# A change to a kernel

A Trainium2 kernel in Tile for eight cores. Each change is traced through the code before it is run; then its result is given, and at the end why.

## The inputs

From the reference program:

~~~python
kernel_name = 'mk_recurrent_d2_jaxref_r8_05c400'
~~~

The reference program's inputs, by name, type and shape, before any split over the cores:

~~~text
L0_attn_X: bfloat16 [4, 1024, 128]
L0_attn_W_qkv: bfloat16 [128, 3072]
L0_attn_W_out: bfloat16 [1024, 128]
L0_ffn_router_w: bfloat16 [8, 128]
L0_ffn_w_fc: bfloat16 [8, 512, 128]
L0_ffn_w_proj: bfloat16 [8, 128, 512]
L0_ffn_shared_fc: bfloat16 [512, 128]
L0_ffn_shared_proj: bfloat16 [128, 512]
L1_attn_dt: bfloat16 [64]
L1_attn_A: bfloat16 [64]
L1_attn_Bmat: bfloat16 [128, 64]
L1_attn_C: bfloat16 [64, 128]
L1_attn_D: bfloat16 [128]
L1_attn_norm_w: bfloat16 [128]
L1_ffn_w_gate: bfloat16 [352, 128]
L1_ffn_w_up: bfloat16 [352, 128]
L1_ffn_w_down: bfloat16 [128, 352]
~~~

## The kernel

This version passes the check below.

~~~python
import numpy as np
import concourse.bass as bass
from concourse import mybir
from concourse.masks import make_identity
F32 = mybir.dt.float32
F16 = mybir.dt.float16
BF = mybir.dt.bfloat16
U32 = mybir.dt.uint32
AL = mybir.AluOpType
AF = mybir.ActivationFunctionType
AX = mybir.AxisListType
H = 16
def input_shard_spec():
    chip = ("core_a", "core_b", "hbm")
    return {
        "L0_attn_X": (("core_a", "core_b"), None, None),
        "L0_ffn_w_fc": (chip, None, None),
        "L0_ffn_w_proj": (chip, None, None),
    }
def kernel(tc, ins, outs):
    nc = tc.nc
    out = outs[0]
    V, A, P, T, S = nc.vector, nc.scalar, nc.gpsimd, nc.tensor, nc.sync
    msk = np.zeros((8, 64, 1), np.float32)
    msk[1::2] = 1.0
    msk_d = nc.inline_tensor(msk)
    row0 = np.zeros((128, 2), np.float32)
    row0[1:, 0] = 1.0
    row0[0, 1] = 1.0
    row0_d = nc.inline_tensor(row0)
    from contextlib import ExitStack
    es = ExitStack()
    with es:
        cst = es.enter_context(tc.sbuf_pool(name="cst", bufs=1))
        wk = es.enter_context(tc.sbuf_pool(name="wk", bufs=2))
        qk = es.enter_context(tc.sbuf_pool(name="qk", bufs=3))
        ps = es.enter_context(tc.psum_pool(name="ps", bufs=1))
        wm = ExitStack()
        w2 = wm.enter_context(tc.sbuf_pool(name="w2", bufs=2))
        BANK = dict(mp=0, sc=0, tp=2, av=3, big=4, sp=4, up=4, y0=4, tt=5, gu0=6, ss=3, ua=0, ub=1)
        def big():
            return ps.tile([128, 2, 512], F32, name="big", bufs=2, offset=8192)
        def bank(tag, shape, dt, bufs=1):
            return ps.tile(shape, dt, name=tag, bufs=bufs, offset=BANK[tag] * 2048)
        X = ins["L0_attn_X"]
        x_all = cst.tile([128, 8, 128], BF, name="x_all")
        S.dma_start(out=x_all[:].rearrange("p (g i) d -> p g (i d)", i=2), in_=X[0, :, :].rearrange("(g p i) d -> p g (i d)", p=128, i=2))
        wfc = w2.tile([128, 2, 4, 128], BF, name="wfc", bufs=1)
        wpj = w2.tile([128, 2, 512], BF, name="wpj", bufs=1)
        S.dma_start(out=wfc[:, 0], in_=ins["L0_ffn_w_fc"][0, :, :].rearrange("(p c) d -> p c d", c=4))
        S.dma_start(out=wpj[:, 0, :], in_=ins["L0_ffn_w_proj"][0, :, :])
        wqkv = w2.tile([128, 3072], BF, name="wqkv", bufs=1)
        S.dma_start(out=wqkv[:], in_=ins["L0_attn_W_qkv"][:, :])
        r01 = cst.tile([128, 2], F32, name="r01")
        S.dma_start(out=r01[:], in_=row0_d[:, :])
        rw = cst.tile([8, 128], BF, name="rw")
        S.dma_start(out=rw[:], in_=ins["L0_ffn_router_w"][:, :])
        S.dma_start(out=wfc[:, 1], in_=ins["L0_ffn_shared_fc"][:, :].rearrange("(p c) d -> p c d", c=4))
        S.dma_start(out=wpj[:, 1, :], in_=ins["L0_ffn_shared_proj"][:, :])
        wg = cst.tile([128, 2, 3, 128], BF, name="wg")
        wd = cst.tile([128, 352], BF, name="wd")
        wout = cst.tile([128, 8, 128], BF, name="wout")
        sdt = cst.tile([64, 2], BF, name="sdt")
        dtb = cst.tile([128, 64], BF, name="dtb")
        bm = cst.tile([128, 64], BF, name="bm")
        cm = cst.tile([65, 128], BF, name="cm")
        nw = cst.tile([128, 1], BF, name="nw")
        mk = cst.tile([64, 1], F32, name="mk")
        def late_loads():
            for i, n in enumerate(("L1_ffn_w_gate", "L1_ffn_w_up")):
                S.dma_start(out=wg[:, i, 0:2, :], in_=ins[n][0:256, :].rearrange("(c p) d -> p c d", p=128))
                S.dma_start(out=wg[0:96, i, 2, :], in_=ins[n][256:352, :])
            S.dma_start(out=wd[:], in_=ins["L1_ffn_w_down"][:, :])
            S.dma_start(out=wout[:], in_=ins["L0_attn_W_out"][:, :].rearrange("(c p) d -> p c d", p=128))
            S.dma_start(out=sdt[:, 0:1], in_=ins["L1_attn_dt"][:].rearrange("(s o) -> s o", o=1))
            S.dma_start(out=sdt[:, 1:2], in_=ins["L1_attn_A"][:].rearrange("(s o) -> s o", o=1))
            S.dma_start(out=dtb[:], in_=ins["L1_attn_dt"][:].rearrange("(o s) -> o s", o=1).broadcast_to([128, 64]))
            S.dma_start(out=bm[:], in_=ins["L1_attn_Bmat"][:, :])
            S.dma_start(out=cm[0:64, :], in_=ins["L1_attn_C"][:, :])
            S.dma_start(out=cm[64:65, :], in_=ins["L1_attn_D"][:].rearrange("(o d) -> o d", o=1))
            S.dma_start(out=nw[:], in_=ins["L1_attn_norm_w"][:].rearrange("(d o) -> d o", o=1))
            S.dma_start(out=x_own[:], in_=X[0, :, :].rearrange("(t h p) d -> h p t d", h=2, p=128)[bass.ds(half, 1)].rearrange("h p t d -> (h p) t d"))
            S.dma_start(out=mk[:], in_=msk_d[bass.ds(pid, 1), :, :].rearrange("o p k -> (o p) k"))
        pid = nc.partition_id()
        half = pid % 2
        batch = pid // 2
        wz = cst.tile([128, 512], BF, name="wz")
        V.memset(wz[:], 0.0)
        wup = bank("av", [128, 512], F32)
        for i in range(8):
            T.matmul(wup[:], wz[:, 0:128], wz[:], start=True, stop=True)
        eps = cst.tile([128, 2], F32, name="eps")
        V.memset(eps[:, 0:1], 1e-5)
        V.memset(eps[:, 1:2], 1e-11)
        km = cst.tile([128, 1], F32, name="km")
        V.memset(km[:], -1.5 * 2.0**22)
        wu = cst.tile([128, 4], F32, name="wu")
        V.memset(wu[:], 1.0)
        A.activation(wu[:, 1:2], wu[:, 0:1], AF.Sqrt)
        idb = cst.tile([128, 128], BF, name="idb")
        make_identity(nc, idb[:])
        idh = cst.tile([128, 128], F16, name="idh")
        P.tensor_copy(idh[:], idb[:])
        mh = cst.tile([128, 8], F32, name="mh")
        P.memset(mh[:], -0.5)
        def rsqrt(dst, src, eps, n):
            if eps is not None:
                P.tensor_scalar(dst, src, eps, None, AL.add)
                src = dst
            P.tensor_tensor(dst, src, mh[:, 0:n], AL.pow)
        KM = 1.5 * 2.0**22
        def quant(dst, src, nb, tag, wk=wk, floor=1e-12, EA=V, EM=None, ES=V, act=False):
            n = nb * 16
            sv = src.rearrange("p (b k) -> p b k", k=16)
            am = wk.tile([128, nb], F32, name="q_am" + tag)
            V.tensor_reduce(am[:], sv, axis=AX.X, op=AL.max, apply_absolute_value=True)
            sc = wk.tile([128, nb], F32, name="q_sc" + tag)
            V.tensor_scalar(sc[:], am[:], 1.0 / 6.0, floor, AL.mult, AL.max)
            iv = wk.tile([128, nb], F32, name="q_iv" + tag)
            V.reciprocal(iv[:], sc[:])
            a = wk.tile([128, n], F32, name="q_a" + tag)
            av = a[:].rearrange("p (b k) -> p b k", k=16)
            EA.tensor_tensor(av, sv, iv[:].unsqueeze(2).broadcast_to([128, nb, 16]), AL.mult)
            e = wk.tile([128, n], U32, name="q_e" + tag)
            V.tensor_scalar(e[:], a[:].bitcast(U32), 0x7F800000, None, AL.bitwise_and)
            m = wk.tile([128, n], F32, name="q_m" + tag)
            if act:
                A.activation(m[:], e[:].bitcast(F32), AF.Relu, scale=KM, bias=km[:, 0:1])
            else:
                V.tensor_scalar(m[:], e[:].bitcast(F32), 1.0, KM, AL.max, AL.mult)
            t = wk.tile([128, n], F32, name="q_t" + tag)
            if act:
                V.scalar_tensor_tensor(t[:], m[:], KM, a[:], AL.add, AL.add)
                V.scalar_tensor_tensor(t[:], t[:], KM, m[:], AL.subtract, AL.subtract)
            else:
                ES.tensor_tensor(t[:], a[:], m[:], AL.add)
                ES.tensor_tensor(t[:], t[:], m[:], AL.subtract)
            return (EM or EA).tensor_tensor(dst.rearrange("p (b k) -> p b k", k=16), t[:].rearrange("p (b k) -> p b k", k=16), sc[:].unsqueeze(2).broadcast_to([128, nb, 16]), AL.mult)
        def quant2(dst, src, nb, wk):
            n = nb * 16
            tag = "s%d" % nb
            sv = src.rearrange("p (b k) -> p b k", k=16)
            tl = {}
            def one():
                for k in "m", "c", "i":
                    tl[k] = wk.tile([128, nb], F32, name="q_" + k + tag)
                V.tensor_reduce(tl["m"][:], sv, axis=AX.X, op=AL.max, apply_absolute_value=True)
                V.tensor_scalar(tl["c"][:], tl["m"][:], 1.0 / 6.0, 1e-12, AL.mult, AL.max)
                V.reciprocal(tl["i"][:], tl["c"][:])
                tl["a"] = wk.tile([128, n], F32, name="q_a" + tag)
                P.tensor_tensor(tl["a"][:].rearrange("p (b k) -> p b k", k=16), sv, tl["i"][:].unsqueeze(2).broadcast_to([128, nb, 16]), AL.mult)
            def two():
                a = tl["a"]
                e = wk.tile([128, n], U32, name="q_e" + tag)
                V.tensor_scalar(e[:], a[:].bitcast(U32), 0x7F800000, None, AL.bitwise_and)
                m = wk.tile([128, n], F32, name="q_mm" + tag)
                V.tensor_scalar(m[:], e[:].bitcast(F32), 1.0, KM, AL.max, AL.mult)
                P.tensor_tensor(a[:], a[:], m[:], AL.add)
                P.tensor_tensor(a[:], a[:], m[:], AL.subtract)
                P.tensor_tensor(dst.rearrange("p (b k) -> p b k", k=16), a[:].rearrange("p (b k) -> p b k", k=16), tl["c"][:].unsqueeze(2).broadcast_to([128, nb, 16]), AL.mult)
            return one, two
        xn = w2.tile([128, 8, 128], F16, name="xn", bufs=1)
        xnT = cst.tile([128, 8, 128], F16, name="xnT")
        kT = cst.tile([128, 1024], F16, name="kT")
        Vx = cst.tile([128, 8, 16, 65], F16, name="Vx")
        GT = cst.tile([128, 16, 128], F16, name="GT")
        attn = cst.tile([128, 4, 1024], F16, name="attn")
        attnT = cst.tile([128, 4, 8, 128], F16, name="attnT")
        g0 = cst.tile([128, 4, 128], F32, name="g0")
        rT = cst.tile([128, 8], BF, name="rT")
        wgT = cst.tile([128, 2, 352], F16, name="wgT")
        wdT = cst.tile([128, 3, 128], BF, name="wdT")
        V.memset(Vx[:, :, :, 64], 1.0)
        wall = w2.tile([128, 8, 8, 128], BF, name="wall", bufs=1)
        wmine = w2.tile([128, 8, 128], BF, name="wmine", bufs=1)
        wsh = w2.tile([128, 8, 128], BF, name="wsh", bufs=1)
        def turn(k, w):
            tw = big()[:].rearrange("p a b -> p (a b)").bitcast(BF).rearrange("p (c d) -> p c d", d=128)
            for c in range(4):
                T.transpose(tw[:, c, :], wfc[:, k, c, :], idb[:])
            for c in range(4):
                T.transpose(tw[:, 4 + c, :], wpj[:, k, :].rearrange("p (f c) -> p c f", c=4)[:, c, :], idb[:])
            A.copy(w[:, 0:4, :], tw[:, 0:4, :])
            return A.copy(w[:, 4:8, :], tw[:, 4:8, :])
        wv3 = wqkv[:].rearrange("p (h d j) -> p j h d", d=64, j=3)
        gmine = w2.tile([128, 2, 128], F16, name="gmine", bufs=1)
        def g_own():
            wo = w2.tile([128, 2, 128], BF, name="wo", bufs=1)
            P.tensor_copy(wo[:], wqkv[:, bass.ds(pid * 384, 384)].rearrange("p (x j) -> p j x", j=3)[:, 0:2, :])
            tq = bank("tp", [128, 2, 128], BF)
            for j in range(2):
                T.transpose(tq[:, j, :], wo[:, j, :], idb[:])
            wT2 = w2.tile([128, 2, 128], BF, name="wT2", bufs=1)
            A.mul(wT2[:, 0, :], tq[:, 0, :], 0.125)
            A.copy(wT2[:, 1, :], tq[:, 1, :])
            gq = big()
            for z in range(2):
                T.matmul(gq[:, z, 0:128], wT2[z * 64:z * 64 + 64, 0, :], wT2[z * 64:z * 64 + 64, 1, :], start=True, stop=True)
            g00 = wk.tile([128, 2], F32, name="g00")
            V.tensor_copy(g00[:], gq[:, :, 0])
            V.tensor_tensor(gmine[:], gq[:, :, 0:128], g00[:].unsqueeze(2).broadcast_to([128, 2, 128]), AL.subtract)
        turned = turn(0, wmine)
        for hf in range(2):
            mv = wk.tile([128, 4, 2], F32, name="mv%d" % hf)
            st = wk.tile([128, 4, 6], F32, name="st%d" % hf)
            for t in range(4):
                V.bn_stats(st[:, t, :], x_all[:, hf * 4 + t, :])
            for t in range(4):
                V.bn_aggr(mv[:, t, :], st[:, t, :])
            sd = wk.tile([128, 4], F32, name="sd%d" % hf)
            A.activation(sd[:], mv[:, :, 1], AF.Sqrt, bias=eps[:, 0:1])
            rs = wk.tile([128, 4], F32, name="rs%d" % hf)
            V.reciprocal(rs[:], sd[:])
            nm_ = wk.tile([128, 4], F32, name="nm%d" % hf)
            V.scalar_tensor_tensor(nm_[:], mv[:, :, 0], -1.0, rs[:], AL.mult, AL.mult)
            for t in range(4):
                k = hf * 4 + t
                if t < 3:
                    V.tensor_scalar(xn[:, k, :], x_all[:, k, :], mv[:, t, 0:1], rs[:, t:t + 1], AL.subtract, AL.mult)
                else:
                    A.activation(xn[:, k, :], x_all[:, k, :], AF.Identity, scale=rs[:, t:t + 1], bias=nm_[:, t:t + 1])
            tp = bank("mp", [128, 4, 128], F16, 2)
            for t in range(4):
                T.transpose(tp[:, t, :], xn[:, hf * 4 + t, :], idh[:])
            V.tensor_copy(xnT[:, hf * 4:hf * 4 + 4, :], tp[:])
        with tc.issue_after(turned.ins):
            A.activation(wu[:, 2:3], xn[:, 7, 0:1], AF.Exp, scale=0.0)
        xqT = cst.tile([128, 4, 128], F16, name="xqT")
        V.tensor_copy(xqT[:].rearrange("p t (k i) -> p t i k", i=2), xnT[:, :, bass.ds(half * 64, 64)].rearrange("p (t i) k -> p t i k", i=2))
        x_own = cst.tile([128, 4, 128], BF, name="x_own")
        qrhs = xqT[:].rearrange("p t k -> p (t k)")
        tr = bank("tp", [128, 8], BF)
        T.transpose(tr[:], rw[:], idb[0:8, 0:8])
        V.tensor_copy(rT[:], tr[:])
        lg = bank("tp", [128, 4, 8], F32)
        for t in range(4):
            T.matmul(lg[:, t, :], xqT[:, t, :], rT[:], start=True, stop=True)
        l = wk.tile([128, 4, 8], F32, name="l")
        V.tensor_copy(l[:], lg[:])
        lm = wk.tile([128, 4, 8], F32, name="lm")
        for t in range(4):
            V.max(lm[:, t, :], l[:, t, :])
        ld = wk.tile([128, 4, 8], F32, name="ld")
        V.tensor_tensor(ld[:], l[:], lm[:, :, 0:1].broadcast_to([128, 4, 8]), AL.subtract)
        sel = wk.tile([128, 4, 8], F32, name="sel")
        V.tensor_tensor(sel[:], l[:], lm[:, :, 1:2].broadcast_to([128, 4, 8]), AL.is_ge)
        ex = wk.tile([128, 4, 8], F32, name="ex")
        A.activation(ex[:], ld[:], AF.Exp)
        eh = wk.tile([128, 4, 8], F32, name="eh")
        A.activation(eh[:], ld[:], AF.Exp, scale=0.5)
        rr = wk.tile([128, 4, 8], F32, name="rr")
        V.tensor_tensor(rr[:], eh[:], sel[:], AL.mult)
        zs = wk.tile([128, 4], F32, name="zs")
        V.tensor_reduce(zs[:], ex[:], axis=AX.X, op=AL.add)
        V.tensor_tensor(ex[:], ex[:], sel[:], AL.mult)
        z2 = wk.tile([128, 4], F32, name="z2")
        V.tensor_reduce(z2[:], ex[:], axis=AX.X, op=AL.add)
        zf = wk.tile([128, 4], F32, name="zf")
        V.tensor_scalar(zf[:], zs[:], 1e-9, None, AL.mult)
        V.tensor_tensor(z2[:], z2[:], zf[:], AL.max)
        rden = wk.tile([128, 4], F32, name="rden")
        rsqrt(rden[:], z2[:], None, 4)
        rw_ = wk.tile([128, 8, 4], F16, name="rw_")
        V.tensor_tensor(rw_[:].rearrange("p e t -> p t e"), rr[:], rden[:].unsqueeze(2).broadcast_to([128, 4, 8]), AL.mult)
        V.tensor_scalar(kT[:], xnT[:].rearrange("p t k -> p (t k)"), r01[:, 0:1], r01[:, 1:2], AL.mult, AL.add)
        g_own()
        with tc.collective(replica_groups=[list(range(8))], shared_outs=[wall[:], GT[:]], sems=2) as cc:
            i0 = cc.remote_dma_broadcast_einops(wall[:].rearrange("p r c d -> p r (c d)"), wmine[:].rearrange("p c d -> p (c d)"), remote_sem=cc.sems[0], repeat="R p f -> S p R f")
            i1 = cc.remote_dma_broadcast_einops(GT[:].rearrange("p (r z) i -> p r (z i)", z=2), gmine[:].rearrange("p z i -> p (z i)"), remote_sem=cc.sems[1], repeat="R p f -> S p R f")
            cc.wait_inc(cc.sems[0], i0, acquire=[wall[:]])
            cc.wait_inc(cc.sems[1], i1, acquire=[GT[:]])
        turn(1, wsh)
        R = w2.tile([128, 8, 512], F16, name="R", bufs=1)
        rwT = w2.tile([32, 128], F16, name="rwT", bufs=1)
        def rows():
            tr2 = bank("tp", [32, 128], F16)
            T.transpose(tr2[:], rw_[:].rearrange("p e t -> p (e t)"), idh[:])
            V.tensor_copy(rwT[:], tr2[:])
            rd = nc.dram_tensor("rw_rows", (8, 512), F16, kind="Internal")
            S.dma_start(out=rd[:, :].rearrange("e (t p) -> (e t) p", p=128), in_=rwT[:])
            for e0 in range(2, 8, 2):
                last_R = S.dma_start(out=R[:, e0:e0 + 2, :].rearrange("p e k -> p (e k)"), in_=rd[e0:e0 + 2, :].rearrange("(o e) k -> o (e k)", o=1).broadcast_to([128, 1024]))
            with tc.issue_after(last_R.ins):
                late_loads()
        def vproj(t):
            if t % 2 == 0:
                vp = big()
                for n in range(2):
                    T.matmul(vp[:, n, :], xnT[:, t, :], wv3[:, 2, n * 8:(n + 1) * 8, :], start=True, stop=True)
                A.copy(Vx[:, t, :, 0:64], vp[:].rearrange("p n (h d) -> p (n h) d", d=64))
                return
            for n in range(2):
                vp = bank("mp", [128, 512], F32, 2)
                T.matmul(vp[:], xnT[:, t, :], wv3[:, 2, n * 8:(n + 1) * 8, :], start=True, stop=True)
                V.tensor_copy(Vx[:, t, n * 8:(n + 1) * 8, 0:64], vp[:].rearrange("p (h d) -> p h d", d=64))
        qs, nms, avs, pTs = {}, {}, {}, {}
        last_mm = [None]
        HP = H // 2
        def prep_q(s):
            t, hp = divmod(s, HP)
            qp = bank("tp", [128, 256], F32)
            for z in range(2):
                T.matmul(qp[:, z * 128:(z + 1) * 128], GT[:, 2 * hp + z, :], xqT[:, t, :], start=True, stop=True)
            qs[s] = qk.tile([128, 256], F16, name="qh", bufs=7)
            A.copy(qs[s][:], qp[:])
            nms[s] = qk.tile([128, 2], F16, name="nm", bufs=4)
        def maxpass1(s, i):
            m2 = qk.tile([128, 2], F32, name="m2")
            for n in range(2):
                mp = bank("mp", [128, 512], F32, 2)
                T.matmul(mp[:], qs[s][:, i * 128:(i + 1) * 128], kT[:, n * 512:(n + 1) * 512], start=True, stop=True)
                V.tensor_reduce(m2[:, n:n + 1], mp[:], axis=AX.X, op=AL.max)
            V.tensor_reduce(nms[s][:, i:i + 1], m2[:], axis=AX.X, op=AL.max, negate=True)
        def maxpass(s, i):
            mp = big()
            for n in range(2):
                T.matmul(mp[:, n, :], qs[s][:, i * 128:(i + 1) * 128], kT[:, n * 512:(n + 1) * 512], start=True, stop=True)
            return V.tensor_reduce(nms[s][:, i:i + 1], mp[:].rearrange("p n k -> p (n k)"), axis=AX.X, op=AL.max, negate=True)
        def maxfin(s):
            for i in range(2):
                S.dma_start(out=qs[s][0:1, i * 128:(i + 1) * 128], in_=nms[s][:, i:i + 1])
        def score(s, u):
            sc = bank("sc", [128, 2, 256], F32, 2)
            for i in range(2):
                kt = u * 2 + i
                last_mm[0] = T.matmul(sc[:, i, :], kT[:, kt * 128:(kt + 1) * 128], qs[s][:], start=True, stop=True)
            return A.activation(pTs[s][:, u * 2:u * 2 + 2, :], sc[:], AF.Exp)
        def avpass(s, i):
            if i == 0:
                avs[s] = bank("av", [128, 2, 65], F32)
            for kt in range(8):
                T.matmul(avs[s][:, i, :], pTs[s][:, kt, i * 128:(i + 1) * 128], Vx[:, kt, 2 * (s % HP) + i, :], start=(kt == 0), stop=(kt == 7), skip_group_check=True)
        def avfin(s, eng=None):
            t, hp = divmod(s, HP)
            av = avs.pop(s)
            rc = qk.tile([128, 2], F32, name="rc")
            V.reciprocal(rc[:], av[:, :, 64])
            if eng is V or s % 2 == 0:
                V.tensor_tensor(attn[:, t, hp * 128:(hp + 1) * 128].rearrange("p (z d) -> p z d", z=2), av[:, :, 0:64], rc[:].unsqueeze(2).broadcast_to([128, 2, 64]), AL.mult)
            else:
                for i in range(2):
                    A.mul(attn[:, t, (2 * hp + i) * 64:(2 * hp + i + 1) * 64], av[:, i, 0:64], rc[:, i:i + 1])
            del pTs[s]
        def attn_T(t, cs, eng=None):
            ta = bank("tp", [128, 2, 128], F16)
            for i, c in enumerate(cs):
                T.transpose(ta[:, i, :], attn[:, t, c * 128:(c + 1) * 128], idh[:])
            n = len(cs)
            if eng is V:
                V.tensor_copy(attnT[:, t, cs[0]:cs[0] + n, :], ta[:, 0:n])
            else:
                A.copy(attnT[:, t, cs[0]:cs[0] + n, :], ta[:, 0:n])
        y = bank("av", [128, 4, 128], F32)
        order = [8] + list(range(8))
        wts = {}
        last_pool = [None]
        def moe_x(e):
            if e == 8:
                wts[e] = (wsh, qrhs)
                return
            xsT = w2.tile([128, 512], F16, name="xsT", bufs=3)
            if e < 2:
                rp = bank("tp", [128, 4, 128], F32)
                for t in range(4):
                    T.matmul(rp[:, t, :], idh[0:32, e * 4 + t:e * 4 + t + 1].broadcast_to([32, 128]), rwT[:], start=True, stop=True)
                V.tensor_tensor(xsT[:], rp[:].rearrange("p t k -> p (t k)"), qrhs, AL.mult)
            else:
                last_pool[0] = P.tensor_tensor(xsT[:], qrhs, R[:, e, :], AL.mult)
            wts[e] = (wall[:, e], xsT[:])
        moe_x(order[0])
        for n, e in enumerate(order):
            if 1 < n < 8:
                moe_x(order[n + 1])
            w, rhs = wts.pop(e)
            hs = w2.tile([128, 4, 512], F16, name="hs")
            hq = w2.tile([128, 4, 512], F16, name="hq")
            for c2 in range(2):
                z = big()
                for i in range(2):
                    T.matmul(z[:, i, :], w[:, c2 * 2 + i, :], rhs, start=True, stop=True)
                sl = slice(c2 * 2, c2 * 2 + 2)
                A.activation(hs[:, sl, :], z[:], AF.Relu)
                V.tensor_tensor(hq[:, sl, :], hs[:, sl, :], hs[:, sl, :], AL.mult)
            if n == 0:
                for t in range(4):
                    vproj(t)
                rows()
                for t in range(4, 8):
                    vproj(t)
                moe_x(order[1])
                moe_x(order[2])
            if 2 <= n < 8:
                if n % 2 == 0:
                    prep_q(n // 2 - 1)
                maxpass1(n // 2 - 1, n % 2)
                if n % 2 == 1:
                    maxfin(n // 2 - 1)
            if n == 7:
                prep_q(3)
            for c in range(4):
                for t in range(4):
                    T.matmul(y[:, t, :], hq[:, c, t * 128:(t + 1) * 128], w[:, 4 + c, :],
                             start=(n == 0 and c == 0 and t == 0), stop=(n == 8 and c == 3), skip_group_check=True)
        yf = w2.tile([128, 4, 128], F32, name="yf")
        V.tensor_scalar(yf[:], y[:], 0.5, None, AL.mult)
        th = w2.tile([128, 4, 128], F32, name="th")
        A.activation(th[:], yf[:], AF.Tanh)
        P.tensor_scalar(th[:], th[:], 1.0, None, AL.add)
        P.tensor_tensor(g0[:], th[:], yf[:], AL.mult)
        wm.close()
        pt = es.enter_context(tc.sbuf_pool(name="pt", bufs=3, reuse_waits="tile"))
        w4 = es.enter_context(tc.sbuf_pool(name="w4", bufs=1, reuse_waits="tile"))
        wgq = cst.tile([128, 2, 3, 128], F16, name="wgq")
        wdq = cst.tile([128, 384], BF, name="wdq")
        def consts(i):
            if i < 2:
                P.memset(wg[96:128, i, 2, :], 0.0)
                quant(wgq[:, i].rearrange("p c d -> p (c d)"), wg[:, i].rearrange("p c d -> p (c d)"), 24, "w", w4, EA=P, ES=P)
            else:
                P.memset(wdq[:, 352:384], 0.0)
                for t in range(4):
                    P.memset(hq2[t][:, 352:384], 0.0)
                quant(wdq[:, 0:352], wd[:], 22, "w", w4, EA=P, ES=P)
        def consts_T(i):
            if i < 2:
                tg = bank("tp", [128, 3, 128], F16)
                for c in range(3):
                    T.transpose(tg[:, c, :], wgq[:, i, c, :], idh[:])
                A.copy(wgT[:, i, :], tg[:].rearrange("p c d -> p (c d)")[:, 0:352])
                return
            td = bank("tp", [128, 3, 128], BF)
            for c in range(3):
                T.transpose(td[:, c, :], wdq[:, c * 128:(c + 1) * 128], idb[:])
            A.copy(wdT[:], td[:])
        hq2 = [cst.tile([128, 384], BF, name="hq2_%d" % t) for t in range(4)]
        nwf = cst.tile([128, 1], F32, name="nwf")
        bms = cst.tile([128, 64], F16, name="bms")
        sf = cst.tile([64, 4], F32, name="sf")
        ab = cst.tile([64, 128], F32, name="ab")
        ap = cst.tile([64, 128], F32, name="ap")
        zz = cst.tile([64, 128], F32, name="zz")
        xst = cst.tile([65, 4, 128], F16, name="xst")
        aph = cst.tile([64, 128], F16, name="aph")
        cs = cst.tile([64, 4, 128], F16, name="cs")
        sb = cst.tile([64, 8], F32, name="sb")
        ee = cst.tile([64, 6], F32, name="ee")
        k1 = cst.tile([64, 1], F32, name="k1")
        base = cst.tile([64, 1], F32, name="base")
        c3 = cst.tile([64, 1], F32, name="c3")
        stl = [cst.tile([64, 3 if i == 0 else 1], F32, name="stl%d" % i) for i in range(2)]
        sall = [cst.tile([64, 8, 3 if i == 0 else 1], F32, name="sall%d" % i) for i in range(2)]
        mine = [cst.tile([128, 128], BF, name="mine%d" % i) for i in range(4)]
        every = [cst.tile([128, 8, 128], BF, name="every%d" % i) for i in range(4)]
        def ssm_consts():
            P.tensor_copy(nwf[:], nw[:])
            dtf = cst.tile([128, 64], F32, name="dtf")
            A.activation(dtf[:], dtb[:], AF.Tanh, scale=0.5)
            P.tensor_scalar(dtf[:], dtf[:], 0.5, 0.5, AL.mult, AL.add)
            P.tensor_tensor(dtf[:], dtf[:], bm[:], AL.mult)
            P.tensor_scalar(bms[:], dtf[:], nwf[:], None, AL.mult)
            A.activation(sf[:, 0:1], sdt[:, 0:1], AF.Tanh, scale=0.5)
            P.tensor_scalar(sf[:, 0:1], sf[:, 0:1], 0.5, 0.5, AL.mult, AL.add)
            A.activation(sf[:, 1:2], sdt[:, 1:2], AF.Abs)
            P.tensor_tensor(sf[:, 2:3], sf[:, 0:1], sf[:, 1:2], AL.mult)
            A.activation(sf[:, 3:4], sf[:, 2:3], AF.Exp, scale=-1.0)
            P.memset(ab[:], 1.0)
            P.tensor_scalar(ab[:], ab[:], sf[:, 3:4], None, AL.mult)
            P.memset(zz[:], 0.0)
            P.memset(xst[64:65, :, :], 1.0)
            V.tensor_tensor_scan(ap[:], ab[:], zz[:], 1.0, AL.mult, AL.add)
            P.tensor_copy(aph[:], ap[:])
            P.tensor_scalar(k1[:], ap[:, 127:128], -1.0, None, AL.add)
            P.tensor_tensor(k1[:], k1[:], mk[:], AL.mult)
            P.tensor_scalar(k1[:], k1[:], 1.0, None, AL.add)
            P.memset(sb[:], 0.0)
        x2 = cst.tile([128, 4, 128], F32, name="x2")
        xn2 = cst.tile([128, 4, 128], F32, name="xn2")
        un = w4.tile([128, 4, 128], F16, name="un")
        uT = w4.tile([128, 4, 128], F16, name="uT")
        xq = w4.tile([128, 4, 128], F16, name="xq")
        xq2T = w4.tile([128, 4, 128], F16, name="xq2T")
        stt = cst.tile([64, 4, 128], F32, name="stt")
        gt = cst.tile([128, 4, 128], F32, name="gt")
        mvA = wk.tile([128, 2, 2], F32, name="mvA", bufs=1)
        rsA = wk.tile([128, 2, 2], F32, name="rsA", bufs=1)
        def wout_mm(sp, t, cs):
            for c in cs:
                T.matmul(sp[:], attnT[:, t, c, :], wout[:, c, :], start=(c == 0), stop=(c == 7), skip_group_check=True)
        def stats(t, mv):
            st = wk.tile([128, 6], F32, name="stb")
            V.bn_stats(st[:], x2[:, t, :])
            V.bn_aggr(mv[:], st[:])
        def scan(t):
            up = bank("tp" if t < 3 else "up", [64, 128], F32)
            T.matmul(up[:], bms[:], uT[:, t, :], start=True, stop=True)
            V.tensor_tensor_scan(stt[:, t, :], ab[:], up[:], 0.0, AL.mult, AL.add)
        def states(t):
            A.copy(xst[0:64, t, :], stt[:, t, :])
        def exchange(i):
            inc = cc.remote_dma_broadcast_einops(sall[i][:], stl[i][:], remote_sem=cc.sems[i], repeat="R p f -> S p R f")
            cc.wait_inc(cc.sems[i], inc, acquire=[sall[i][:]])
        def carry():
            V.tensor_copy(ee[:].rearrange("p (t h) -> p h t", h=2), sall[0][:].rearrange("p (b h) t -> p b h t", h=2)[:, bass.ds(batch, 1), :, :].rearrange("p b h t -> p (b h) t"))
            V.tensor_tensor_scan(sb[:, 1:7], ap[:, 127:128].broadcast_to([64, 6]), ee[:], 0.0, AL.mult, AL.add)
            V.tensor_tensor(base[:], sb[:, 6:7], k1[:], AL.mult)
            for t in range(3):
                A.mul(cs[:, t, :], cm[0:64, :], sb[:].rearrange("p (t h) -> p t h", h=2)[:, t, bass.ds(half, 1)])
        def ss_mm(t):
            ss = bank("ss" if t == 3 else ("ua", "ub")[t % 2], [128, 128], F32)
            T.matmul(ss[:], xst[:, t, :], cm[:], start=True, stop=False)
            T.matmul(ss[:], aph[:], cs[:, t, :], start=False, stop=True)
            return ss
        def send(t, p0=0, p1=128, k=None):
            k = 2 + t if k is None else k
            inc = cc.remote_dma_broadcast_einops(every[t][p0:p1], mine[t][p0:p1], remote_sem=cc.sems[k], repeat="R p f -> S p R f")
            return k, inc, t, p0, p1
        def store(sent, eng):
            k, inc, t, p0, p1 = sent
            cc.wait_inc(cc.sems[k], inc, acquire=[every[t][p0:p1]])
            ov = out[:, :, :].rearrange("b (t h p) f -> p t h b f", t=4, h=2)
            for h in range(2):
                (S if h == 0 else eng).dma_start(out=ov[p0:p1, t, h], in_=every[t][p0:p1].rearrange("p (b h) f -> p h b f", h=2)[:, h])
        def fin(t):
            ss = ss_mm(t)
            sv = wk.tile([128, 128], F32, name="ssv")
            A.copy(sv[:], ss[:])
            P.tensor_tensor(gt[:, t, :], sv[:], gt[:, t, :], AL.mult)
            P.tensor_tensor(mine[t][:], gt[:, t, :], x2[:, t, :], AL.add)
        class Tail:
            def __init__(self, t):
                self.t = t
                self.qx = quant2(xq[:, t, :], xn2[:, t, :], 8, w4)
                self.steps = [self.s1, self.s2, self.s3, self.s4, self.s5, self.s6, self.s7, self.s8]
            def s1(self):
                t = self.t
                sp = bank("tp", [128, 128], F32)
                wout_mm(sp, t, range(8))
                V.tensor_tensor(x2[:, t, :], sp[:], g0[:, t, :], AL.mult)
                P.tensor_tensor(x2[:, t, :], x2[:, t, :], x_own[:, t, :], AL.add)
            def s2(self):
                t = self.t
                mv = wk.tile([128, 2], F32, name="mvt")
                stats(t, mv)
                rs = wk.tile([128, 2], F32, name="rst")
                P.tensor_scalar(rs[:, 0:1], mv[:, 1:2], 1e-5, None, AL.add)
                P.tensor_scalar(rs[:, 1:2], mv[:, 1:2], 1.0 + 1e-6, 1e-11, AL.mult, AL.add)
                P.tensor_tensor(rs[:], rs[:], mh[:, 0:2], AL.pow)
                P.tensor_scalar(xn2[:, t, :], x2[:, t, :], mv[:, 0:1], rs[:, 0:1], AL.subtract, AL.mult)
                P.tensor_scalar(un[:, t, :], x2[:, t, :], mv[:, 0:1], rs[:, 1:2], AL.subtract, AL.mult)
            def s3(self):
                self.qx[0]()
            def s4(self):
                t = self.t
                self.qx[1]()
                tu = bank("tp", [128, 128], F16)
                T.transpose(tu[:], un[:, t, :], idh[:])
                A.copy(uT[:, t, :], tu[:])
                scan(t)
                states(t)
                if t == 2:
                    P.tensor_copy(stl[0][:], stt[:, 0:3, 127])
                    exchange(0)
            def s5(self):
                t = self.t
                tq2 = bank("tp", [128, 128], F16)
                T.transpose(tq2[:], xq[:, t, :], idh[:])
                A.copy(xq2T[:, t, :], tq2[:])
                gp = bank("tp", [128, 352], F32)
                T.matmul(gp[:], xq2T[:, t, :], wgT[:, 0, :], start=True, stop=True)
                th = wk.tile([128, 352], F32, name="thA")
                A.activation(th[:], gp[:], AF.Tanh, scale=0.5)
                V.scalar_tensor_tensor(th[:], th[:], 1.0, gp[:], AL.add, AL.mult)
                gp = bank("tp", [128, 352], F32)
                T.matmul(gp[:], xq2T[:, t, :], wgT[:, 1, :], start=True, stop=True)
                V.scalar_tensor_tensor(th[:], th[:], 0.5, gp[:], AL.mult, AL.mult)
                self.qh = quant2(hq2[t][:, 0:352], th[:], 22, w4)
            def s6(self):
                self.qh[0]()
            def s7(self):
                self.qh[1]()
            def s8(self):
                t = self.t
                th3 = bank("ua" if t == 2 else "tp", [128, 3, 128], BF)
                for c in range(3):
                    T.transpose(th3[:, c, :], hq2[t][:, c * 128:(c + 1) * 128], idb[:])
                hT = wk.tile([128, 3, 128], BF, name="hT")
                A.copy(hT[:], th3[:])
                yp = bank("ub" if t == 2 else "tp", [128, 128], F32)
                for c in range(3):
                    T.matmul(yp[:], hT[:, c, :], wdT[:, c, :], start=(c == 0), stop=(c == 2))
                th = wk.tile([128, 128], F32, name="thy")
                A.activation(th[:], yp[:], AF.Tanh, scale=0.5)
                A.mul(gt[:, t, :], yp[:], 0.5)
                P.tensor_scalar(th[:], th[:], 1.0, None, AL.add)
                return P.tensor_tensor(gt[:, t, :], gt[:, t, :], th[:], AL.mult)
        NS = 4 * HP
        tails = [Tail(t) for t in range(3)]
        plan = {}
        for t in range(3):
            for f, o in zip(tails[t].steps, (0, 1, 3, 4, 6, 7, 9, 11) if t < 2 else (0, 1, 2, 3, 5, 6)):
                plan.setdefault(HP * (t + 1) + o, []).append(f)
        sent = {}
        def fin01(t):
            fin(t)
            sent[t] = send(t)
            store(sent[t], S)
        plan[30].append(carry)
        cc = es.enter_context(tc.collective(replica_groups=[list(range(8))], shared_outs=[x[:] for x in sall + every], sems=7))
        for s_ in range(NS):
            pTs[s_] = pt.tile([128, 8, 256], BF, name="pT")
            last_exp = score(s_, 0)
            if s_ > 0:
                avpass(s_ - 1, 0)
            if s_ + 4 < NS:
                prep_q(s_ + 4)
            last_exp = score(s_, 1)
            if s_ > 0:
                avpass(s_ - 1, 1)
                avfin(s_ - 1)
            if s_ + 3 < NS:
                last_max = maxpass(s_ + 3, 0)
            last_exp = score(s_, 2)
            if s_ + 3 < NS:
                last_max = maxpass(s_ + 3, 1)
            last_exp = score(s_, 3)
            if s_ + 3 < NS:
                maxfin(s_ + 3)
            if s_ >= 2 and s_ % 2 == 0:
                attn_T((s_ - 2) // HP, [(s_ - 2) % HP, (s_ - 2) % HP + 1])
            if s_ in (3, 5, 7, 9):
                with tc.issue_after(last_exp.ins), tc.issue_after(last_max.ins), tc.issue_after(last_pool[0].ins):
                    if s_ == 3:
                        ssm_consts()
                    else:
                        consts((s_ - 5) // 2)
            if s_ in (9, 11, 13):
                consts_T((s_ - 9) // 2)
            for f in plan.get(s_, ()):
                with tc.issue_after(last_exp.ins), tc.issue_after(last_mm[0].ins), tc.issue_after(last_max.ins):
                    f()
        A.activation(wu[:, 3:4], pTs[NS - 1][:, 7, 255:256], AF.Sqrt, scale=0.0, bias=eps[:, 0:1])
        tails[2].s7()
        sp = bank("sp", [128, 128], F32)
        wout_mm(sp, 3, range(6))
        avpass(NS - 1, 0)
        avpass(NS - 1, 1)
        avfin(NS - 1, V)
        attn_T(3, [6, 7], V)
        wout_mm(sp, 3, [6, 7])
        V.tensor_tensor(x2[:, 3, :], sp[:], g0[:, 3, :], AL.mult)
        V.tensor_tensor(x2[:, 3, :], x2[:, 3, :], x_own[:, 3, :], AL.add)
        mv = wk.tile([128, 2], F32, name="mvb")
        stats(3, mv)
        sd = wk.tile([128, 2], F32, name="sdb")
        fin01(0)
        fin01(1)
        A.activation(sd[:, 0:1], mv[:, 1:2], AF.Sqrt, bias=eps[:, 0:1])
        A.activation(sd[:, 1:2], mv[:, 1:2], AF.Sqrt, scale=1.0 + 1e-6, bias=eps[:, 1:2])
        rs = wk.tile([128, 2], F32, name="rsb")
        V.reciprocal(rs[:, 0:1], sd[:, 0:1])
        V.reciprocal(rs[:, 1:2], sd[:, 1:2])
        nb_ = wk.tile([128, 1], F32, name="nb_")
        V.scalar_tensor_tensor(nb_[:], mv[:, 0:1], -1.0, rs[:, 1:2], AL.mult, AL.mult)
        A.activation(un[:, 3, :], x2[:, 3, :], AF.Identity, scale=rs[:, 1:2], bias=nb_[:])
        V.tensor_scalar(xn2[:, 3, :], x2[:, 3, :], mv[:, 0:1], rs[:, 0:1], AL.subtract, AL.mult)
        tu = bank("tp", [128, 128], F16)
        T.transpose(tu[:], un[:, 3, :], idh[:])
        last_uT = A.copy(uT[:, 3, :], tu[:])
        with tc.issue_after(last_uT.ins):
            A.activation(wu[:, 3:4], sd[:, 1:2], AF.Silu, scale=0.0)
        scan(3)
        V.tensor_copy(stl[1][:], stt[:, 3, 127:128])
        exchange(1)
        states(3)
        with tc.issue_after(cc.triggers[-1].ins):
            tails[2].s8()
        if True:
            for z in range(2):
                quant(xq[:, 3, z * 64:(z + 1) * 64], xn2[:, 3, z * 64:(z + 1) * 64], 4, "x%d" % z)
            tq2 = bank("tt", [128, 128], F16)
            T.transpose(tq2[:], xq[:, 3, :], idh[:])
            A.copy(xq2T[:, 3, :], tq2[:])
            gu = bank("gu0", [128, 2, 512], F32)
            T.matmul(gu[:, 0, 0:352], xq2T[:, 3, :], wgT[:, 0, :], start=True, stop=True)
            T.matmul(gu[:, 1, 0:352], xq2T[:, 3, :], wgT[:, 1, :], start=True, stop=True)
            sg = wk.tile([128, 352], F32, name="sg")
            hh = wk.tile([128, 352], F32, name="hh")
            halves = ((0, 192), (192, 352))
            for f0, f1 in halves:
                last_sg = A.activation(sg[:, f0:f1], gu[:, 0, f0:f1], AF.Silu)
                V.tensor_tensor(hh[:, f0:f1], sg[:, f0:f1], gu[:, 1, f0:f1], AL.mult)
            fin(2)
            sent[2] = send(2)
            store(sent[2], S)
            for z, (f0, f1) in enumerate(halves):
                quant(hq2[3][:, f0:f1], hh[:, f0:f1], (f1 - f0) // 16, "h%d" % z)
            A.activation(c3[:], sall[1][:].rearrange("p (b h) o -> p b (h o)", h=2)[:, bass.ds(batch, 1), 0], AF.Identity, scale=mk[:], bias=base[:])
            last_cs = A.mul(cs[:, 3, :], cm[0:64, :], c3[:])
            ss = ss_mm(3)
            th3 = bank("tt", [128, 3, 128], BF)
            for c in range(3):
                T.transpose(th3[:, c, :], hq2[3][:, c * 128:(c + 1) * 128], idb[:])
            hT = wk.tile([128, 3, 128], BF, name="hT")
            with tc.issue_after(last_cs.ins):
                A.copy(hT[:], th3[:])
            y2 = bank("y0", [128, 128], F32)
            for c in range(3):
                T.matmul(y2[:], hT[:, c, :], wdT[:, c, :], start=(c == 0), stop=(c == 2))
            A.activation(gt[:, 3, :], y2[:], AF.Silu)
            V.tensor_tensor(gt[:, 3, :], ss[:], gt[:, 3, :], AL.mult)
            V.tensor_tensor(mine[3][:], gt[:, 3, :], x2[:, 3, :], AL.add)
            sa, sb_ = send(3, 0, 64, 5), send(3, 64, 128, 6)
            store(sa, A)
            store(sb_, A)
~~~

## The check

Each version is built for the chip and then run in the instruction-level simulator with its race detector on. The run must end, and the outputs must be finite and agree with the reference within bounds. A version can fail by a data race, a semaphore race, a deadlock, NaN or inf, wrong values, a read of memory that it has not written, or a refusal by the build. The simulator fills memory that was never written with NaN and refuses most reads of bytes that still belong to an earlier tile. Tile gives a tile its slot at its first write; tiles of one tag take their slots in the order in which the code first writes them, while other ready work may be reordered; a deadlock over slots is found when the kernel is built. The race detector takes semaphore waits and drains, with what follows from them, as order. Queue order serves between TensorE's matmuls and transposes, except in the row-tile case below; on another engine it does not order a compute instruction's write after an earlier compute instruction's read, whatever the distance. It also counts as data races, when nothing orders them, two engines on one PSUM bank and 32-partition quadrant, reads included; two matmuls from different row tiles of one tiling mode into one bank and quadrant; and two Pool instructions in which different Q7 cores both read or both write the same 16 partitions, the cores being counted from each operand's start partition. A wait on an engine's compute instruction covers its earlier compute instructions. Most reads of SBUF or PSUM bytes last written under another tensor's name are refused, padding included.

## Change 1, to the kernel above

~~~diff
--- before.py
+++ after.py
@@ -37,7 +37,7 @@
         ps = es.enter_context(tc.psum_pool(name="ps", bufs=1))
         wm = ExitStack()
         w2 = wm.enter_context(tc.sbuf_pool(name="w2", bufs=2))
-        BANK = dict(mp=0, sc=0, tp=2, av=3, big=4, sp=4, up=4, y0=4, tt=5, gu0=6, ss=3, ua=0, ub=1)
+        BANK = dict(mp=0, qp=0, ta=1, tp=2, av=3, big=4, sp=4, up=4, y0=4, tt=5, gu0=6, ss=3, ua=0, ub=1)
         def big():
             return ps.tile([128, 2, 512], F32, name="big", bufs=2, offset=8192)
         def bank(tag, shape, dt, bufs=1):
@@ -196,9 +196,40 @@
             gq = big()
             for z in range(2):
                 T.matmul(gq[:, z, 0:128], wT2[z * 64:z * 64 + 64, 0, :], wT2[z * 64:z * 64 + 64, 1, :], start=True, stop=True)
+            A.copy(gN[:], gq[:, :, 0:128])
             g00 = wk.tile([128, 2], F32, name="g00")
             V.tensor_copy(g00[:], gq[:, :, 0])
             V.tensor_tensor(gmine[:], gq[:, :, 0:128], g00[:].unsqueeze(2).broadcast_to([128, 2, 128]), AL.subtract)
+        SAFE = 70.0
+        gN = w2.tile([128, 2, 128], F16, name="gN", bufs=1)
+        nmine = w2.tile([128, 2], F32, name="nmine", bufs=1)
+        nall = w2.tile([128, 8, 2], F32, name="nall", bufs=1)
+        ones = cst.tile([128, 128], F32, name="ones")
+        P.memset(ones[:], 1.0)
+        flag = cst.tile([128, 1], mybir.dt.int32, name="flag")
+        e0 = cst.tile([1, 128], F16, name="e0")
+        P.memset(e0[:], 0.0)
+        P.memset(e0[:, 0:1], 1.0)
+        negm = cst.tile([1, 64, 128], F16, name="negm")
+        P.memset(negm[:], 0.0)
+        def norms():
+            src = gN
+            for i in range(2):
+                mm = bank("tp", [128, 2, 128], F32)
+                for z in range(2):
+                    T.matmul(mm[:, z, :], src[:, z, :], src[:, z, :], start=True, stop=True)
+                if i == 0:
+                    src = w2.tile([128, 2, 128], F16, name="mN", bufs=1)
+                    V.tensor_copy(src[:], mm[:])
+            sqm = w2.tile([128, 2, 128], F32, name="sqm", bufs=1)
+            A.activation(sqm[:], mm[:], AF.Square)
+            V.tensor_reduce(nmine[:], sqm[:], axis=AX.X, op=AL.add)
+        def check_norms():
+            tot = bank("tp", [128, 16], F32)
+            T.matmul(tot[:], ones[:], nall[:].rearrange("p r z -> p (r z)"), start=True, stop=True)
+            ok = wk.tile([128, 16], F32, name="ok")
+            V.tensor_scalar(ok[:], tot[:], (SAFE / 128.0) ** 8, None, AL.is_le)
+            V.tensor_reduce(flag[:], ok[:], axis=AX.X, op=AL.min)
         turned = turn(0, wmine)
         for hf in range(2):
             mv = wk.tile([128, 4, 2], F32, name="mv%d" % hf)
@@ -264,12 +295,15 @@
         V.tensor_tensor(rw_[:].rearrange("p e t -> p t e"), rr[:], rden[:].unsqueeze(2).broadcast_to([128, 4, 8]), AL.mult)
         V.tensor_scalar(kT[:], xnT[:].rearrange("p t k -> p (t k)"), r01[:, 0:1], r01[:, 1:2], AL.mult, AL.add)
         g_own()
-        with tc.collective(replica_groups=[list(range(8))], shared_outs=[wall[:], GT[:]], sems=2) as cc:
+        with tc.collective(replica_groups=[list(range(8))], shared_outs=[wall[:], GT[:], nall[:]], sems=3) as cc:
             i0 = cc.remote_dma_broadcast_einops(wall[:].rearrange("p r c d -> p r (c d)"), wmine[:].rearrange("p c d -> p (c d)"), remote_sem=cc.sems[0], repeat="R p f -> S p R f")
             i1 = cc.remote_dma_broadcast_einops(GT[:].rearrange("p (r z) i -> p r (z i)", z=2), gmine[:].rearrange("p z i -> p (z i)"), remote_sem=cc.sems[1], repeat="R p f -> S p R f")
+            turn(1, wsh)
+            norms()
+            i2 = cc.remote_dma_broadcast_einops(nall[:], nmine[:], remote_sem=cc.sems[2], repeat="R p f -> S p R f")
             cc.wait_inc(cc.sems[0], i0, acquire=[wall[:]])
             cc.wait_inc(cc.sems[1], i1, acquire=[GT[:]])
-        turn(1, wsh)
+            cc.wait_inc(cc.sems[2], i2, acquire=[nall[:]])
         R = w2.tile([128, 8, 512], F16, name="R", bufs=1)
         rwT = w2.tile([32, 128], F16, name="rwT", bufs=1)
         def rows():
@@ -293,63 +327,58 @@
                 vp = bank("mp", [128, 512], F32, 2)
                 T.matmul(vp[:], xnT[:, t, :], wv3[:, 2, n * 8:(n + 1) * 8, :], start=True, stop=True)
                 V.tensor_copy(Vx[:, t, n * 8:(n + 1) * 8, 0:64], vp[:].rearrange("p (h d) -> p h d", d=64))
-        qs, nms, avs, pTs = {}, {}, {}, {}
+        qs, avs, pTs = {}, {}, {}
         last_mm = [None]
         HP = H // 2
         def prep_q(s):
             t, hp = divmod(s, HP)
-            qp = bank("tp", [128, 256], F32)
+            qp = bank("qp", [128, 256], F32)
             for z in range(2):
-                T.matmul(qp[:, z * 128:(z + 1) * 128], GT[:, 2 * hp + z, :], xqT[:, t, :], start=True, stop=True)
+                T.matmul(qp[:, z * 128:(z + 1) * 128], GT[:, 2 * hp + z, :], xqT[:, t, :], start=True, stop=False, skip_group_check=True)
+            T.matmul(qp[:], e0[:], negm[:, t * 16 + 2 * hp:t * 16 + 2 * hp + 2, :].rearrange("p h k -> p (h k)"), start=False, stop=True, skip_group_check=True)
             qs[s] = qk.tile([128, 256], F16, name="qh", bufs=7)
-            A.copy(qs[s][:], qp[:])
-            nms[s] = qk.tile([128, 2], F16, name="nm", bufs=4)
-        def maxpass1(s, i):
-            m2 = qk.tile([128, 2], F32, name="m2")
-            for n in range(2):
-                mp = bank("mp", [128, 512], F32, 2)
-                T.matmul(mp[:], qs[s][:, i * 128:(i + 1) * 128], kT[:, n * 512:(n + 1) * 512], start=True, stop=True)
-                V.tensor_reduce(m2[:, n:n + 1], mp[:], axis=AX.X, op=AL.max)
-            V.tensor_reduce(nms[s][:, i:i + 1], m2[:], axis=AX.X, op=AL.max, negate=True)
-        def maxpass(s, i):
-            mp = big()
-            for n in range(2):
-                T.matmul(mp[:, n, :], qs[s][:, i * 128:(i + 1) * 128], kT[:, n * 512:(n + 1) * 512], start=True, stop=True)
-            return V.tensor_reduce(nms[s][:, i:i + 1], mp[:].rearrange("p n k -> p (n k)"), axis=AX.X, op=AL.max, negate=True)
-        def maxfin(s):
-            for i in range(2):
-                S.dma_start(out=qs[s][0:1, i * 128:(i + 1) * 128], in_=nms[s][:, i:i + 1])
+            V.tensor_copy(qs[s][:], qp[:])
+        def true_max():
+            nms = w4.tile([128, 64], F16, name="nms")
+            for i in range(64):
+                t, h = divmod(i, 16)
+                qp = bank("tp", [128, 128], F32)
+                T.matmul(qp[:], GT[:, h, :], xqT[:, t, :], start=True, stop=True)
+                qh = w4.tile([128, 128], F16, name="qm")
+                A.copy(qh[:], qp[:])
+                mp = big()
+                for n in range(2):
+                    T.matmul(mp[:, n, :], qh[:], kT[:, n * 512:(n + 1) * 512], start=True, stop=True)
+                V.tensor_reduce(nms[:, i:i + 1], mp[:].rearrange("p n k -> p (n k)"), axis=AX.X, op=AL.max, negate=True)
+            tn = bank("tp", [64, 128], F16)
+            T.transpose(tn[:], nms[:], idh[:])
+            nT = w4.tile([64, 128], F16, name="nT")
+            A.copy(nT[:], tn[:])
+            S.dma_start(out=negm[:], in_=nT[:])
         def score(s, u):
-            sc = bank("sc", [128, 2, 256], F32, 2)
-            for i in range(2):
-                kt = u * 2 + i
-                last_mm[0] = T.matmul(sc[:, i, :], kT[:, kt * 128:(kt + 1) * 128], qs[s][:], start=True, stop=True)
-            return A.activation(pTs[s][:, u * 2:u * 2 + 2, :], sc[:], AF.Exp)
+            sc = big()
+            sv = sc[:].rearrange("p a (b q) -> p (a b) q", q=256)
+            for i in range(4):
+                kt = u * 4 + i
+                last_mm[0] = T.matmul(sv[:, i, :], kT[:, kt * 128:(kt + 1) * 128], qs[s][:], start=True, stop=True)
+            return A.activation(pTs[s][:, u * 4:u * 4 + 4, :], sv, AF.Exp)
         def avpass(s, i):
             if i == 0:
                 avs[s] = bank("av", [128, 2, 65], F32)
             for kt in range(8):
                 T.matmul(avs[s][:, i, :], pTs[s][:, kt, i * 128:(i + 1) * 128], Vx[:, kt, 2 * (s % HP) + i, :], start=(kt == 0), stop=(kt == 7), skip_group_check=True)
-        def avfin(s, eng=None):
+        def avfin(s):
             t, hp = divmod(s, HP)
             av = avs.pop(s)
             rc = qk.tile([128, 2], F32, name="rc")
             V.reciprocal(rc[:], av[:, :, 64])
-            if eng is V or s % 2 == 0:
-                V.tensor_tensor(attn[:, t, hp * 128:(hp + 1) * 128].rearrange("p (z d) -> p z d", z=2), av[:, :, 0:64], rc[:].unsqueeze(2).broadcast_to([128, 2, 64]), AL.mult)
-            else:
-                for i in range(2):
-                    A.mul(attn[:, t, (2 * hp + i) * 64:(2 * hp + i + 1) * 64], av[:, i, 0:64], rc[:, i:i + 1])
+            V.tensor_tensor(attn[:, t, hp * 128:(hp + 1) * 128].rearrange("p (z d) -> p z d", z=2), av[:, :, 0:64], rc[:].unsqueeze(2).broadcast_to([128, 2, 64]), AL.mult)
             del pTs[s]
-        def attn_T(t, cs, eng=None):
-            ta = bank("tp", [128, 2, 128], F16)
+        def attn_T(t, cs):
+            ta = bank("ta", [128, 2, 128], F16)
             for i, c in enumerate(cs):
                 T.transpose(ta[:, i, :], attn[:, t, c * 128:(c + 1) * 128], idh[:])
-            n = len(cs)
-            if eng is V:
-                V.tensor_copy(attnT[:, t, cs[0]:cs[0] + n, :], ta[:, 0:n])
-            else:
-                A.copy(attnT[:, t, cs[0]:cs[0] + n, :], ta[:, 0:n])
+            V.tensor_copy(attnT[:, t, cs[0]:cs[0] + len(cs), :], ta[:])
         y = bank("av", [128, 4, 128], F32)
         order = [8] + list(range(8))
         wts = {}
@@ -389,14 +418,8 @@
                     vproj(t)
                 moe_x(order[1])
                 moe_x(order[2])
-            if 2 <= n < 8:
-                if n % 2 == 0:
-                    prep_q(n // 2 - 1)
-                maxpass1(n // 2 - 1, n % 2)
-                if n % 2 == 1:
-                    maxfin(n // 2 - 1)
-            if n == 7:
-                prep_q(3)
+            if n == 5:
+                check_norms()
             for c in range(4):
                 for t in range(4):
                     T.matmul(y[:, t, :], hq[:, c, t * 128:(t + 1) * 128], w[:, 4 + c, :],
@@ -432,6 +455,11 @@
             for c in range(3):
                 T.transpose(td[:, c, :], wdq[:, c * 128:(c + 1) * 128], idb[:])
             A.copy(wdT[:], td[:])
+        safe = nc.values_load(flag[0:1, 0:1], min_val=0, max_val=1)
+        with tc.If(safe == 0):
+            true_max()
+        for s_ in range(4):
+            prep_q(s_)
         hq2 = [cst.tile([128, 384], BF, name="hq2_%d" % t) for t in range(4)]
         nwf = cst.tile([128, 1], F32, name="nwf")
         bms = cst.tile([128, 64], F16, name="bms")
@@ -617,18 +645,10 @@
             if s_ > 0:
                 avpass(s_ - 1, 1)
                 avfin(s_ - 1)
-            if s_ + 3 < NS:
-                last_max = maxpass(s_ + 3, 0)
-            last_exp = score(s_, 2)
-            if s_ + 3 < NS:
-                last_max = maxpass(s_ + 3, 1)
-            last_exp = score(s_, 3)
-            if s_ + 3 < NS:
-                maxfin(s_ + 3)
             if s_ >= 2 and s_ % 2 == 0:
                 attn_T((s_ - 2) // HP, [(s_ - 2) % HP, (s_ - 2) % HP + 1])
             if s_ in (3, 5, 7, 9):
-                with tc.issue_after(last_exp.ins), tc.issue_after(last_max.ins), tc.issue_after(last_pool[0].ins):
+                with tc.issue_after(last_exp.ins), tc.issue_after(last_pool[0].ins):
                     if s_ == 3:
                         ssm_consts()
                     else:
@@ -636,7 +656,7 @@
             if s_ in (9, 11, 13):
                 consts_T((s_ - 9) // 2)
             for f in plan.get(s_, ()):
-                with tc.issue_after(last_exp.ins), tc.issue_after(last_mm[0].ins), tc.issue_after(last_max.ins):
+                with tc.issue_after(last_exp.ins), tc.issue_after(last_mm[0].ins):
                     f()
         A.activation(wu[:, 3:4], pTs[NS - 1][:, 7, 255:256], AF.Sqrt, scale=0.0, bias=eps[:, 0:1])
         tails[2].s7()
@@ -644,8 +664,8 @@
         wout_mm(sp, 3, range(6))
         avpass(NS - 1, 0)
         avpass(NS - 1, 1)
-        avfin(NS - 1, V)
-        attn_T(3, [6, 7], V)
+        avfin(NS - 1)
+        attn_T(3, [6, 7])
         wout_mm(sp, 3, [6, 7])
         V.tensor_tensor(x2[:, 3, :], sp[:], g0[:, 3, :], AL.mult)
         V.tensor_tensor(x2[:, 3, :], x2[:, 3, :], x_own[:, 3, :], AL.add)
~~~

### Trace

1. Hunks in order.
 - `BANK`: `sc` goes; `qp=0` and `ta=1` come.
 - `g_own` adds `A.copy(gN[:], gq[:, :, 0:128])`.
 - New tiles are `gN`, `nmine`, `nall`, `ones`, `flag`, `e0`, `negm`, with functions `norms` and `check_norms`.
 - The collective gets a third shared output and semaphore, and `turn(1, wsh)` moves inside it.
 - `prep_q` adds a third matmul into `qp`, and its copy moves to the vector engine. `maxpass1`, `maxpass`, `maxfin` and `nms` go.
 - `true_max` is added under `tc.If(safe == 0)`.
 - `score` now takes `big()` with four key tiles a call. `avfin` and `attn_T` use the vector engine only.
 - The MoE loop drops the early max work and calls `check_norms` at n == 5. The main loop drops scores 2 and 3, and `last_max`.

2. PSUM map. `qp` is [128,256] fp32, 1 KiB in bank 0. `ta` is in bank 1, `tp` in 2, `av` in 3, and `big` uses banks 4-5 and 6-7. Does `qp` meet a live `mp`? `mp` is now used only by the xn transposes and `vproj`, which all end before the first `prep_q`, and `ua`/`ub` come after the last `prep_q` (s_ = 27). The allocator orders tiles at one offset as it did for `mp` and `sc`. No two of the loop's tags share a bank.

3. `score`. `sc` is [128,2,512]; the view `p (a b) q` with q=256 gives [128,4,256], each slice 1 KiB within a bank. u=0 writes kt 0..3 and u=1 writes 4..7, so all eight slices of `pTs[s]` are filled before `avpass`. Each matmul has `start=True, stop=True`, so one matmul clearing another's bits loses nothing. Closed.

4. `prep_q` in detail, s=0. The lines are:
 - z=0: `T.matmul(qp[:, 0:128], ..., start=True, stop=False)`
 - z=1: the same on `qp[:, 128:256]`, again `start=True`
 - then `T.matmul(qp[:], e0[:], negm..., start=False, stop=True)` over all 256 columns.

 Which written-bits does the third matmul find? The Trainium skill's PSUM page states that a `first_mm` matmul clears the bits of the whole 2 KiB bank on the quadrants it writes, whichever bytes it touches. Both halves lie in bank 0 and all four quadrants.
 - After z=0: columns 0..127 set.
 - After z=1: the bank is cleared, then columns 128..255 set. Columns 0..127 keep their data with the bit clear.
 - Third matmul, no start flag: columns 128..255 accumulate; columns 0..127 are overwritten.

 `skip_group_check=True` on all three switches off the group check by name, so no refusal is to be expected from it.

5. What stands in columns 0..127 afterwards? `e0` is 1 at column 0 and 0 elsewhere, so the product is `negm` in row 0 and zero in rows 1..127. The projection of head 2*hp is gone. `V.tensor_copy(qs[s][:], qp[:])` carries this into every `qs[s]`, s=0, 15 and 31 alike. The existing `y` group, by contrast, starts only at `n == 0 and c == 0 and t == 0`, which fits the bank rule.

6. Consequence. kT row 0 is 1, since `r01` multiplies row 0 by 0 and adds 1. For even heads the score is then the same for every key: `negm`, which is 0 when the flag is safe. Exp gives 1 everywhere, the sum is 1024, and the head returns the plain mean of V. That is finite and wrong in half of the heads. On the unsafe path exp(-max) is still constant over keys, and it could underflow only for a max near 88 or more.

7. Could an earlier fault come first? The K=1 matmul `e0` after K=128 into one bank: these are of different tiling modes, on one queue. `ss_mm` likewise mixes K=65 and K=64 in a bank, and the check's rule names row tiles of one mode only, so no race is counted. Operands: `e0` and `negm` are both fp16 at partition 0.

8. Unwritten reads. `e0` and `negm` are fully memset on GpSimd. `ones` is memset. `gN` is created before `g_own()` is called. `nall` is filled by the broadcast and acquired by `cc.wait_inc(cc.sems[2], ...)` before `check_norms`. `flag` is written on 128 partitions before `values_load`. `nmine` is written by the reduce before i2. All written first.

9. `norms`. mm = gNᵀgN, copied to fp16, then squared again, and the sum of squares over the rows' totals bounds σ⁸; the threshold is (70/128)⁸. Pairs of ACT and DVE reads of `gq` share banks, and the framework serializes same-bank pairs. `tp` has one slot: the first `mm` is read into `mN` before the second is written. Every core sees the same `nall`, so the branch agrees across cores.

10. Space, in bytes. `cst`: 83462 before, plus `negm` 16384, `ones` 512, `e0` 256, `flag` 4, makes 100618. `wk` is about 31176, `qk` about 3608, and `w2` 70400 plus 2120, which is 72520. The total is 207922 against about 208 KiB. About 4,900 remain, and rounding small tiles to 32 bytes takes under 2 KiB. After `wm.close()` the `pt` and `w4` pools need about 30 KB, less than `w2` did. It fits.

11. Waits that left with removed blocks. `maxfin`'s DMA wrote `qs[s][0:1]`; that row now comes from the matmul, so nothing else waited on it. `last_max` is gone from both `issue_after` lists, and no use remains. `true_max` writes `negm` inside the If, before the `prep_q` calls that follow in program order.

12. `avfin` on the vector engine reads `av` in PSUM with `rc` from SBUF: one PSUM tensor input, legal. `attn_T` always gets two column blocks, so `ta[:]` is wholly written.

13. Weighing. The cleared bits of step 4 occur on every schedule, since the three matmuls are in queue order. They zero the query of every even head without an error. The remaining uncertainty is the size of the scores: if they were tiny, a uniform softmax would differ little, but the printed lines do not give the weights' scale. The forecast is finite outputs outside the bounds.

Verdict before the run: it gives wrong values (chance of passing: 9 in 100).

### Result

The version produced NaN or inf.

~~~text
concourse.bass_interp.WorkerFailure: Worker process crashed during simulation: 1 (exit code 1), 2 (exit code 1), 3 (exit code 1), 4 (exit code 1), 5 (exit code 1), 6 (exit code 1), 7 (exit code 1), 8 (exit code 1)
Worker 1 raised bass_rust.NonfiniteError: rc_1364 has 8192 nonfinite elements, 50%
(The other workers' errors are in this exception's `raised`, and on stderr.)
~~~

## Trying a fix

Step 4 found it: z=1's `start=True` clears the even head's bits. Likely `safe == 0` ran `true_max`; step 6's underflow then zeroes that sum. `rc_1364`, broadcast to [128, 2, 64], has 16384 elements: 8192 are one head. Only z=0 may clear the bank.

~~~diff
--- before.py
+++ after.py
@@ -335,5 +335,5 @@
             qp = bank("qp", [128, 256], F32)
             for z in range(2):
-                T.matmul(qp[:, z * 128:(z + 1) * 128], GT[:, 2 * hp + z, :], xqT[:, t, :], start=True, stop=False, skip_group_check=True)
+                T.matmul(qp[:, z * 128:(z + 1) * 128], GT[:, 2 * hp + z, :], xqT[:, t, :], start=(z == 0), stop=False, skip_group_check=True)
             T.matmul(qp[:], e0[:], negm[:, t * 16 + 2 * hp:t * 16 + 2 * hp + 2, :].rearrange("p h k -> p (h k)"), start=False, stop=True, skip_group_check=True)
             qs[s] = qk.tile([128, 256], F16, name="qh", bufs=7)
~~~

With z=0 alone clearing bank 0, z=1 finds its columns clear and overwrites them, and the `e0` matmul adds `negm` to both heads, so the largest score is near 0 and each sum near 1 or more. No tile or byte is added. The risk is a fault hidden behind the early stop: a race in the later loop or tail, or a value outside the bounds. Passing is more likely than not. Chance of passing: 77 in 100.

The patched version passed the check.

The pass confirms that keeping z=1 from clearing the bank removes the nonfinite reciprocals. It cures the fault and adds no order, tile or matmul. Which arm of `safe` ran is not printed, but with a safe flag the even head's sum would have been 1024, so the nonfinite `rc_1364` points to `true_max`. The forecast's "the largest score is near 0" holds only where `true_max` ran; with a safe flag `negm` is 0 and nothing is shifted. The patched version was not run on a chip.

## Why change 1 failed

The Trainium skill's PSUM page gives the rule: `first_mm` clears the written-bits of the whole 2 KiB bank on its quadrants, not the data. Before the change each z matmul was complete in itself, and `maxfin` put the shift into `qs[s]` by DMA, so no later matmul relied on the bits. A chip is harmed too: the page measured the overwrite on trn2, without any error. Whether the sum also reaches 0 there was not run.

The trace in hindsight. Steps 4 and 5 hold, and the patched version bears them out. Steps 6 and 13 went wrong over how the fault would show. Step 6 says "That is finite and wrong in half of the heads", and sets the other arm aside with "it could underflow only for a max near 88 or more". That assumed a safe flag, or modest maxima, without support.

The printed code pointed at the other arm. The passing kernel subtracts a true maximum for every query, and the change puts a new `true_max` behind `SAFE = 70.0`, so large scores were provided for. Once that arm runs, nothing cancels the even head's shift, and the sum can reach 0 just where `V.reciprocal` reads it.

Step 13 weighed only tiny scores, the opposite case. Its "They zero the query of every even head" also drops what step 5 had found: row 0 still holds `negm`, which is nonzero when `true_max` has run on large scores. The scale of the drawn inputs is not printed, so wrong values could not be excluded, but NaN or inf deserved the comparison.

To carry over. When matmuls on parts of one PSUM bank, in the same quadrants, each carry `start=True` and a later one is to accumulate onto an earlier part, follow the bits over the whole bank on those quadrants. Then follow the lost term through both branches, since a max shift left alone can drive a softmax sum to zero.
